# Rescheduling of the per-group maxima turns and the first-pass lead in the attention pipeline

A Trainium2 kernel in raw Bass, reviewed for correctness before it was run.

## The reference

~~~python
import numpy as np
import jax
import jax.numpy as jnp
def _softmax(x, axis=-1):
    return jax.nn.softmax(x, axis=axis)
def _gelu(x):
    return jax.nn.gelu(x, approximate=True)
def _silu(x):
    return jax.nn.silu(x)
def _sigmoid(x):
    return jax.nn.sigmoid(x)
def _layernorm(x, axis=-1, eps=1e-05):
    m = jnp.mean(x, axis=axis, keepdims=True)
    v = jnp.var(x, axis=axis, keepdims=True)
    return (x - m) / jnp.sqrt(v + eps)
def _scatter_add(tgt, idx, src, axis=0):
    return tgt.at[idx].add(src)
def _segment_sum(src, seg, n):
    return jax.ops.segment_sum(src, seg, n)
kernel_name = 'mk_seq_postln_d1_jaxref_r8_b17c87'
def setup_inputs(seed: int=0):
    np.random.seed(seed)
    _w = jnp.asarray
    def _L0_attn_setup():
        import jax, jax.numpy as jnp
        import numpy as np
        B, N, D = (8, 128, 512)
        H = 8
        HEAD_DIM = D // H
        E = HEAD_DIM // H
        key = jax.random.key(seed)
        ks = jax.random.split(key, 7)
        s = 0.02
        return {'x': jax.random.normal(ks[0], (B, N, D), dtype=jnp.float32), 'Wqk_w': jax.random.normal(ks[1], (2 * HEAD_DIM, D), dtype=jnp.float32) * s, 'Wqk_b': jnp.zeros((2 * HEAD_DIM,), dtype=jnp.float32), 'Wv_w': jax.random.normal(ks[2], (HEAD_DIM, D), dtype=jnp.float32) * s, 'Wv_b': jnp.zeros((HEAD_DIM,), dtype=jnp.float32), 'Wo_w': jax.random.normal(ks[3], (D, HEAD_DIM), dtype=jnp.float32) * s, 'Wo_b': jnp.zeros((D,), dtype=jnp.float32)}
    _L0_attn_in = _L0_attn_setup()
    def _L0_ffn_setup():
        import jax, jax.numpy as jnp
        import numpy as np
        H = 512
        I = 1792
        G = 128
        def dequant(q, s, g=G):
            O, In = q.shape
            return (q.reshape(O, In // g, g).astype(s.dtype) * s[:, :, None]).reshape(O, In)
        key = jax.random.key(seed)
        ks = jax.random.split(key, 7)
        x = jax.random.normal(ks[0], (2, 256, H), dtype=jnp.float32)
        def mk_qlinear(kq, ksc, out_d, in_d):
            q = jax.random.randint(kq, (out_d, in_d), -8, 8, dtype=jnp.int32)
            s = jax.random.uniform(ksc, (out_d, in_d // G), dtype=jnp.float32, minval=0.005, maxval=0.02)
            return (q, s)
        gate_q, gate_s = mk_qlinear(ks[1], ks[2], I, H)
        up_q, up_s = mk_qlinear(ks[3], ks[4], I, H)
        down_q, down_s = mk_qlinear(ks[5], ks[6], H, I)
        return {'x': x, 'gate_q': gate_q, 'gate_s': gate_s, 'up_q': up_q, 'up_s': up_s, 'down_q': down_q, 'down_s': down_s}
    _L0_ffn_in = _L0_ffn_setup()
    _d = {'L0_attn_x': _L0_attn_in['x'], 'L0_attn_Wqk_w': _L0_attn_in['Wqk_w'], 'L0_attn_Wqk_b': _L0_attn_in['Wqk_b'], 'L0_attn_Wv_w': _L0_attn_in['Wv_w'], 'L0_attn_Wv_b': _L0_attn_in['Wv_b'], 'L0_attn_Wo_w': _L0_attn_in['Wo_w'], 'L0_attn_Wo_b': _L0_attn_in['Wo_b'], 'L0_ffn_gate_q': _L0_ffn_in['gate_q'], 'L0_ffn_gate_s': _L0_ffn_in['gate_s'], 'L0_ffn_up_q': _L0_ffn_in['up_q'], 'L0_ffn_up_s': _L0_ffn_in['up_s'], 'L0_ffn_down_q': _L0_ffn_in['down_q'], 'L0_ffn_down_s': _L0_ffn_in['down_s']}
    _x0 = _d['L0_attn_x']
    _d['L0_attn_x'] = jax.random.normal(jax.random.fold_in(jax.random.key(seed), 1), (2, 1024, 512), dtype=_x0.dtype)
    del _x0
    return _d
def reference(L0_attn_x, L0_attn_Wqk_w, L0_attn_Wqk_b, L0_attn_Wv_w, L0_attn_Wv_b, L0_attn_Wo_w, L0_attn_Wo_b, L0_ffn_gate_q, L0_ffn_gate_s, L0_ffn_up_q, L0_ffn_up_s, L0_ffn_down_q, L0_ffn_down_s):
    def _L0_attn_ref(x, Wqk_w, Wqk_b, Wv_w, Wv_b, Wo_w, Wo_b):
        import jax, jax.numpy as jnp
        import numpy as np
        B, N, D = (8, 128, 512)
        H = 8
        HEAD_DIM = D // H
        E = HEAD_DIM // H
        b, n, _ = x.shape
        qk = (x @ Wqk_w.T + Wqk_b).reshape(b, n, H, E, 2)
        q = jnp.transpose(qk[..., 0], (0, 2, 1, 3))
        k = jnp.transpose(qk[..., 1], (0, 2, 1, 3))
        v = (x @ Wv_w.T + Wv_b).reshape(b, n, H, E)
        v = jnp.transpose(v, (0, 2, 1, 3))
        scores = jnp.einsum('bhqd,bhkd->bhqk', q, k)
        attn = jax.nn.softmax(scores, axis=-1) / jnp.asarray(HEAD_DIM ** 0.5, x.dtype)
        out = jnp.einsum('bhsl,bhlv->bhsv', attn, v)
        out = jnp.transpose(out, (0, 2, 1, 3)).reshape(b, n, H * E)
        return out @ Wo_w.T + Wo_b
    def _L0_ffn_ref(x, gate_q, gate_s, up_q, up_s, down_q, down_s):
        import jax, jax.numpy as jnp
        import numpy as np
        H = 512
        I = 1792
        G = 128
        def dequant(q, s, g=G):
            O, In = q.shape
            return (q.reshape(O, In // g, g).astype(s.dtype) * s[:, :, None]).reshape(O, In)
        Wg = dequant(gate_q, gate_s)
        Wu = dequant(up_q, up_s)
        Wd = dequant(down_q, down_s)
        gate_score = jax.nn.silu(jnp.einsum('bsh,ih->bsi', x, Wg))
        intermediate = gate_score * jnp.einsum('bsh,ih->bsi', x, Wu)
        return jnp.einsum('bsi,hi->bsh', intermediate, Wd)
    x = L0_attn_x
    x = _layernorm(x + _L0_attn_ref(x, L0_attn_Wqk_w, L0_attn_Wqk_b, L0_attn_Wv_w, L0_attn_Wv_b, L0_attn_Wo_w, L0_attn_Wo_b), axis=-1)
    x = _layernorm(x + _L0_ffn_ref(x, L0_ffn_gate_q, L0_ffn_gate_s, L0_ffn_up_q, L0_ffn_up_s, L0_ffn_down_q, L0_ffn_down_s), axis=-1)
    return x
_drawn_inputs = setup_inputs
def setup_inputs(seed=0):
    import zlib
    import numpy as np
    out = dict(_drawn_inputs(seed))
    spreads = {'L0_attn_Wqk_b': (0.0, 0.8), 'L0_attn_Wv_b': (0.0, 0.8), 'L0_attn_Wo_b': (0.0, 0.1)}
    factors = {'L0_attn_Wqk_w': 8.0, 'L0_attn_Wv_w': 8.0, 'L0_attn_Wo_w': 8.0}
    for name, (base, spread) in spreads.items():
        noise = np.random.default_rng([zlib.crc32(name.encode()), seed]).standard_normal(out[name].shape)
        drawn = base * np.exp(spread * noise) if base else spread * noise
        out[name] = jnp.asarray(drawn.astype(out[name].dtype))
    for name, factor in factors.items():
        out[name] = (out[name] * factor).astype(out[name].dtype)
    return out
~~~

## The kernel before

This version passed the check below.

Parts that the change does not touch are left out, as marked.

~~~python
from contextlib import ExitStack
import numpy as np
import concourse.bass as bass
from concourse import mybir
ALU = mybir.AluOpType
ACT = mybir.ActivationFunctionType
F32 = mybir.dt.float32
F16 = mybir.dt.float16
I32 = mybir.dt.int32
AX = mybir.AxisListType
P = 128
B, N, D = 2, 1024, 512
T = B * N
H, E = 8, 8
HD = H * E
I = 1792
C = D // P
G = I // P
TB = 512
NB = T // TB
BT = TB // P
KT = N // P
TH = H // 2
ROWS = P // 2
MROW = 4 * E
PARTS = 4 * (1 + N // TB)
VC = 32
HG = 4
NG = H // HG
STEPS = NG * KT
ALL = NB * STEPS
FG = HG * BT * 2
FIRST = NB * NG * FG
AHEAD = FG + 14
TILES = NB * G
LAG = 3
EARLY = 4
NM = 6
HELD = 4
LOW = 8
ROWS_D = G + 1
TINY = 2.0 ** -62
EPS = 1e-5
MINUS_ONES = float(np.array([0xBC00BC00], np.uint32).view(np.float32)[0])
def build(nc, x, xT, wqkT, bqk, wvT, bv, woT, bo, gq, gs, uq, us, dq, ds, ds_next, spread, out):
    ctx = ExitStack()
    with ctx:
        def sb(name, shape, dt):
            return ctx.enter_context(nc.sbuf_tensor(name, shape, dt))
        def sem(name):
            return ctx.enter_context(nc.semaphore(name))
        stack = [sb(f"stack{b}", [P, 2 * TH * N], F16) for b in range(B)]
        qs = [stack[b][:, 0:TH * N].rearrange("p (k t n) -> p k t n", k=N // TB, t=TH) for b in range(B)]
        ks = [stack[b][:, TH * N:].rearrange("p (t n) -> p t n", t=TH) for b in range(B)]
        mparts = stack[1][:, 0:2 * NM * TB].rearrange("p (s k n) -> p s k n", s=2, k=NM)
        wd = sb("wd", [P, G, D], F16)
        pick = sb("pick", [P, 2, 2, TH, P], F16)
        kbias = sb("kbias", [P, 1], F32)
        tops = sb("tops", [P, 3], F32)
        row = sb("row", [P, 4], F32)
        unit = sb("unit", [P, B], F32)
        gamma = sb("gamma", [P, B], F32)
        arena = sb("arena", [P, NB, C * TB], F32)
        xt = [arena[:, k, :].rearrange("p (c n) -> p c n", c=C) for k in range(2)]
        vst = [arena[:, 2 + b, :].rearrange("p (k h v) -> p k h v", k=KT, h=H) for b in range(B)]
        x1t = [arena[:, k, :].bitcast(F16).rearrange("p (t m n) -> p t m n", t=BT, n=P) for k in range(NB)]
        x1v = [arena[:, k, :].bitcast(F16).rearrange("p (t s c n) -> p s c t n", t=BT, s=2, c=C) for k in range(NB)]
        x1 = sb("x1", [P, T // P, D], F32)
        qkf = x1[:, 8:10, :].rearrange("p a n -> p (a n)")
        high, low = [x1[:, 12 + i, :].bitcast(F16) for i in range(2)]
        vtmp = x1[:, 15, :]
        wg = sb("wg", [P, C, I], F16)
        wu = sb("wu", [P, C, I], F16)
        pbuf = sb("pbuf", [P, 4, 2 * TB], F32)
        sg = [pbuf[:, 0, k * TB:(k + 1) * TB] for k in range(2)]
        wob = sb("wob", [P, BT, D], F32)
        split = sb("split", [P, BT, 2, D], F16)
        wqk_s = sb("wqk_s", [P, C, 2 * HD], F32)
        bo_s = wqk_s[:, :, :].rearrange("p c n -> p (c n)")
        wv_s = sb("wv_s", [P, C, HD], F32)
        wo_s = sb("wo_s", [2 * HD, D], F32)
        bqk_s = sb("bqk_s", [P, 1], F32)
        bv_s = sb("bv_s", [P, 1], F32)
        rows_low = stack[0][:, :].bitcast(F32).rearrange("p (g n) -> p g n", n=D)
        rows_high = pbuf[:, 1:4, :].rearrange("p a (g n) -> p (a g) n", n=D)
        SPAN = ROWS_D * D // P
        both = rows_low[:, 4, 0:2 * SPAN]
        own_s, next_s = [both[:, k * SPAN:(k + 1) * SPAN] for k in range(2)]
        tiny = rows_low[:, 5, 0:2 * SPAN]
        down_s = rows_low[:, 6, 0:SPAN]
        first_row = bo_s
        last_row, last_wd = [wob[:, k, :] for k in range(2)]
        scales = sb("scales", [P, 2 * G * C], F32)
        gs_s, us_s = [scales[:, k * G * C:(k + 1) * G * C].rearrange("p (g c) -> p g c", g=G) for k in range(2)]
        small = sb("small", [P, 2 * G * C], F32)
        ratio = sb("ratio", [P, 2 * G * C], F32)
        gr, ur = [ratio[:, k * G * C:(k + 1) * G * C].rearrange("p (g c) -> p g c", g=G) for k in range(2)]
        ident = sb("ident", [P, P], F32)
        absb = sb("absb", [P, 1], F32)
# ... lines 100 to 117 left out
        ps = ctx.enter_context(nc.psum_tensor("ps", [P, 8, TB], F32))
        bank = [ps[:, k, :] for k in range(8)]
        AVB = 6
        VTB = (3, 2)
        gbank, ubank = (bank[4], bank[7]), (bank[5], bank[6])
        RING = (4, 5, 7)
# ... lines 124 to 169 left out
        s_mxc = sem("maxima_combined")
        s_msp = sem("maxima_split")
        s_mrow = sem("max_parts_ready")
        s_mld = [sem(f"max_rows_in_stack{g}") for g in range(NG)]
        s_scf = sem("scores_full")
        s_exp = sem("exp_done")
        s_av = sem("av_step_done")
        s_ave = sem("av_evacuated")
        s_rec = sem("denominators_inverted")
        s_add = sem("attention_added")
        s_bn = sem("ln_stats_of_tile")
        s_st = sem("ln_mean_variance_ready")
        s_ve = sem("ln_variance_plus_eps")
        s_rstd = sem("ln_inverse_ready")
        s_x1 = sem("x1_ready")
        s_hi = sem("x1_high_ready")
        s_lo = sem("x1_low_ready")
        s_x1t = [sem(f"x1t_turned{u}") for u in range(NB)]
        s_raw = sem("scales_guarded")
        s_ratio = sem("scale_ratios_ready")
        s_gf = [sem(f"gate_group_full{k}") for k in range(2)]
        s_gs = [sem(f"gate_group_scaled{k}") for k in range(2)]
        s_uf = [sem(f"up_group_full{k}") for k in range(2)]
        s_us = [sem(f"up_group_scaled{k}") for k in range(2)]
        s_mh = sem("inner_high_ready")
        s_ml = sem("inner_low_ready")
        s_df = [sem(f"down_group_full{k}") for k in range(BT)]
        s_dr = [sem(f"down_group_scaled{k}") for k in range(BT)]
        s_tr = sem("results_added_by_pool")
        s_resid = sem("residual_scaled")
        s_first = sem("first_down_row_loaded")
        s_lastw = sem("last_tile_weights_and_row_scaled")
        s_neg = sem("last_means_negated")
        s_cent = sem("last_tiles_centred_by_act")
        s_cent3 = sem("last_tile_centred_by_dve")
        s_resa = sem("last_results_by_act")
        s_res = sem("result_ready")
        s_out = sem("output_stored")
        block = ctx.enter_context(nc.Block())
        def firsts_at(n, pair):
            m = AHEAD + 4 * n + 2 * pair
            return range(m, min(m + 2, FIRST))
        def ring_uses_at(n, pair):
            uses = [("first", m) for m in firsts_at(n, pair)]
            if (n, pair) in TOPS_AT:
                uses.append((TOPS_AT[n, pair], 1))
            return uses
        TOPS_AT = {(2, 1): "tops"}
        before = [("first", n) for n in range(AHEAD)]
        before.insert(FG + 6, ("M", 0))
        ring_order = before + [use for n in range(ALL) for pair in range(2) for use in ring_uses_at(n, pair)]
        ring_index = {use: i for i, use in enumerate(ring_order)}
        def ring_bank(*use):
            return bank[RING[ring_index[use] % 3]]
        def ring_count(*use):
            return ring_index[use] + 1
        def wait_ring_read(engine, kind, n):
            if kind == "first":
                engine.wait_ge(s_rr, n + 1)
            elif kind == "tops":
                engine.wait_ge(s_row, 6)
            else:
                engine.wait_ge(s_m0, 1)
        def turns_at(n, pair):
            if pair == 0:
                return []
            f, r = divmod(n + 3, KT)
            if r == 0 and f < NB * NG:
                return [("M", f, 0)]
            f, r = divmod(n - 9, KT)
            if r == 0 and 0 <= f < LASTF:
                return [("avT", f, 0)]
            r = n - STEPS
            if r == 2:
                return [("attT", 0, 0)]
            if r in WO_AT:
                return [("wo", 0, WO_AT.index(r))]
            return []
        WO_AT = (3, 4)
        LASTF = NB * NG - 2
        DRAIN = ALL - 11
        ASIDE = {DRAIN: ("attT", 1, 0), DRAIN + 1: ("wo", 1, 0), DRAIN + 3: ("wo", 1, 1), DRAIN + 4: ("avT", LASTF, 0),
                 DRAIN + 6: ("attT", 2, 0), DRAIN + 7: ("wo", 2, 0), DRAIN + 9: ("wo", 2, 1)}
        aside = list(ASIDE.values())
        copied = [use for use in aside for _ in range({"avT": 0, "attT": 1, "wo": 2}[use[0]])]
        copy_count = {use: i + 1 for i, use in enumerate(copied)}
        def aside_bank(*use):
            return 4 if use[0] == "wo" else 7
        def before_in_bank(*use):
            return [other for other in aside[:aside.index(use)] if aside_bank(*other) == aside_bank(*use)][-1:]
        def aside_at(n, pair):
            return [ASIDE[n]] if pair and n in ASIDE else []
        tail = [("avT", NB * NG - 1, 0), ("attT", NB - 1, 0), ("wo", NB - 1, 0), ("wo", NB - 1, 1)]
        def in_shared_banks():
            order = []
            for n in range(ALL):
                for pair in range(2):
                    order += [("scores", n, pair)] + turns_at(n, pair)
            return order + tail
        shared = in_shared_banks()
        shared_index = {use: i for i, use in enumerate(shared)}
        all_turns = [use for n in range(ALL) for use in aside_at(n, 1) + turns_at(n, 1)] + tail
        turn_count = {use: i + 1 for i, use in enumerate(all_turns)}
        out_count = {use: i + 1 for i, use in enumerate(use for use in all_turns if use[0] != "avT" and use not in aside)}
        def wait_aside_read(engine, use):
            if use[0] == "avT":
                engine.wait_ge(s_norm, use[1] + 1)
            else:
                engine.wait_ge(s_aside, copy_count[use])
        def wait_attT(engine, u):
            if ("attT", u, 0) in copy_count:
                engine.wait_ge(s_aside, copy_count["attT", u, 0])
            else:
                engine.wait_ge(s_read, out_count["attT", u, 0])
        def shared_banks(*use):
            return 2 * ((shared_index[use] + 1) % 2)
        def wait_shared_read(engine, kind, n, k):
            if kind == "scores":
                engine.wait_ge(s_exp, 2 * n + k + 1)
            elif kind == "avT":
                engine.wait_ge(s_norm, n + 1)
            else:
                engine.wait_ge(s_read, out_count[kind, n, k])
        placed = [use for t in range(TH) for use in ((1, 0, t), (0, 0, t), (1, 1, t))]
        def put_bank(n):
            return bank[(0, 1, AVB)[n] if n < 3 else (AVB, 3)[(n - 3) % 2]]
        def half_slots(kind, part):
            return slice(part, part + 3, 2) if kind == 0 else slice(2 * part, 2 * part + 2)
        def place_rows(engine, jj):
            for kind in range(2):
                for part in range(2):
                    for slot in range(4)[half_slots(kind, part)]:
                        r, at = ROWS * jj + E * slot, kind * HD + jj * HD // 2
                        src = (high, low)[part][at:at + HD // 2, :]
                        if kind:
                            engine.dma_start(ks[1][r:r + E, :, :], src).then_inc(s_stk1[jj], 16)
                            continue
                        for k in range(N // TB):
                            engine.dma_start(qs[1][r:r + E, k, :, :], src[:, k * TB:(k + 1) * TB])\
                                .then_inc(s_stk1[jj], 16)
        def first_unit(n):
            u, r = divmod(n, H * BT * 2)
            g, r = divmod(r, FG)
            tt, r = divmod(r, BT * 4)
            qt, r = divmod(r, 4)
            half, jj = divmod(r, 2)
            return u, g, tt, qt, half, jj
        def slots_of_periods():
            slots, ended, t = {}, {}, 0
            last = {0: [[], [], [], [tail[0]]], 1: [[tail[1]], [], [tail[2]], []], 2: [[tail[3]], [], [], []]}
            for p in range(2 * TILES):
                slots[p] = [[("tail", *use) for use in uses] for uses in last.get(p, [[]] * C)]
                if p >= HELD and t < TILES and t + LAG <= p:
                    two = t + LAG < p and t % G < G - 1
                    downs = [("down", t + i, k) for i in range(1 + two) for k in range(BT)]
                    slots[p] = [downs[k * (1 + two):(k + 1) * (1 + two)] for k in range(BT)]
                    t += 1 + two
                    if t % G == 0:
                        ended[t // G - 1] = p
            return slots, ended
        slots, ended = slots_of_periods()
        PERIODS = max(p for p in slots if any(slots[p])) + 1
        IN_DRAIN = {("gate", 0, 0), ("up", 0, 0)}
        LAST_ORDER = (0, 1, 2, 3)
        STATS_AT = {1: 5, 2: 12, 3: 19}
        RESULT_AT = (26, 34, 48)
        RESIDUAL_AT = (26, 27, 33, 34, 35, 40, 41, 42, 43, 44)
        LAST_ROW_AT = 49
        LAST_BLOCK = (NB - 1) * G
# ... lines 339 to 343 left out
        def down_row(i):
            return rows_low[:, i, :] if i < LOW else rows_high[:, i - LOW, :]
        @block.sync
        def _(sp):
# ... lines 348 to 369 left out
            def max_rows(f):
                u, g = divmod(f, NG)
                if f:
                    sp.wait_ge(s_read, out_count["M", f, 0])
                else:
                    sp.wait_ge(s_m0, 1)
                sp.wait_ge(s_rf, ring_count("first", (f + 1) * FG - 1))
                b, k = divmod(u, N // TB)
                for jj in range(2):
                    r = ROWS * jj + MROW
# ... lines 380 to 401 left out
            def turn_x1(u):
                for t in range(BT):
# ... lines 404 to 406 left out
                    sp.dma_start_transpose(x1t[u][:, t, :, :], split[:, t, :, :].rearrange("p s d -> p (s d)"))\
                        .then_inc(s_x1t[u], 16)
            for f in range(4, NB * NG):
                max_rows(f)
                if f == 5:
                    sp.wait_ge(s_scf, 2 * ALL // B)
                    sp.dma_start(own_s, ds).then_inc(s_ds, 16)
                    sp.dma_start(next_s, ds_next).then_inc(s_ds, 16)
# ... lines 415 to 420 left out
            sp.dma_start(rows_low[:, 0:LOW, :], spread[1:LOW + 1, :].partition_broadcast(P)).then_inc(s_rows[0], 16)
            sp.wait_ge(s_av, 2 * ALL)
            sp.dma_start(rows_high[:, 0:G - LOW, :], spread[LOW + 1:ROWS_D, :].partition_broadcast(P)).then_inc(s_rows[1], 16)
            for u in range(1, NB):
# ... lines 425 to 439 left out
        def _(pool):
# ... lines 441 to 501 left out
            def load_weights(f):
                pool.wait_ge(s_mld[f % NG], 16 * 2 * (f // NG + 1))
                if f == 2:
                    for c in range(C):
# ... lines 506 to 536 left out
            def add_bias(b):
# ... lines 538 to 540 left out
                nc.gpsimd.tensor_tensor(half, half, bo_s.unsqueeze(1).to_broadcast([P, N // P, D]), ALU.add)\
                  .then_inc(s_xb, 1)
            for f in range(2, NB * NG):
                split_max(f)
                if f == 2:
# ... lines 546 to 568 left out
            def scale_residual(k, j):
# ... lines 570 to 574 left out
                x1_t = x1[:, BT * (NB - 1) + k, :]
                nc.gpsimd.tensor_tensor(x1_t, x1_t, down_row(j - 1) if j else first_row, ALU.mult).then_inc(s_resid, 1)
            def last_tile():
                pool.wait_ge(s_rows[1], 16)
# ... lines 579 to 608 left out
        def _(act):
            def project_qk(b, k):
                if b == 0:
                    act.wait_ge(s_top, k + 1)
                else:
                    act.wait_ge(s_proj, (4, 6)[k])
                if b and k == 0:
# ... lines 616 to 618 left out
            def project_v(b):
                act.wait_ge(s_proj, (3, 5)[b])
                if b:
                    act.wait_ge(s_vt, b)
                else:
                    act.wait_ge(s_wv, 32)
                nc.scalar.activation(vtmp, bank[2], ACT.Identity, bias=bv_s[:]).then_inc(s_projr, 1)
# ... lines 626 to 637 left out
            def keep(n):
                kind, k, t = placed[n]
                act.wait_ge(s_put, n + 1)
                if kind:
                    nc.scalar.activation(ks[0][:, t, k * TB:(k + 1) * TB], put_bank(n), ACT.Identity,
                                         bias=kbias[:]).then_inc(s_kept, 1)
                else:
                    nc.scalar.activation(qs[0][:, k, t, :], put_bank(n), ACT.Copy).then_inc(s_kept, 1)
            def exps(n, pair):
# ... lines 647 to 652 left out
                nc.scalar.activation(pbuf[:, pi % 4, :].rearrange("p (a n) -> p a n", a=2), ps[:, at:at + 2, :], ACT.Exp,
                                     scale=gamma[:, n // (ALL // B):n // (ALL // B) + 1]).then_inc(s_exp, 1)
            def av_out(f):
                act.wait_ge(s_av, 2 * (f + 1) * KT)
                if f >= 2:
                    act.wait_ge(s_of, turn_count["avT", f - 2, 0])
# ... lines 659 to 663 left out
            def max_out(f):
                act.wait_ge(s_of, turn_count["M", f, 0])
                if f >= 2:
                    act.wait_ge(s_mld[f % NG], 16 * 2 * (f // NG))
                src = bank[shared_banks("M", f, 0)][0:3 * HG * BT, :].bitcast(F16)[:, 0:P]
                nc.scalar.activation(mrows[:, f % 2, :], src, ACT.Copy).then_inc(s_read, 1)
# ... lines 670 to 706 left out
            project_qk(1, 1)
            for n in range(ALL):
                for pair in range(2):
                    exps(n, pair)
                    if pair and n and n % KT == 0:
                        av_out(n // KT - 1)
                    for use in turns_at(n, pair):
                        turn_out(*use)
            nc.scalar.activation(warm[:], mhalf[:, 0:1], ACT.Silu)
            av_out(NB * NG - 1)
            act.wait_ge(s_ratio, 1)
            act.wait_ge(s_av, 2 * ALL)
            def scale_gate(t, c):
                if ("gate", t, c) in IN_DRAIN:
# ... lines 721 to 734 left out
            def slot(p, k):
                for what, *args in slots[p][k]:
                    if what == "tail":
                        turn_out(*args)
            for p in range(PERIODS):
# ... lines 740 to 763 left out
            def scale_result(k):
                x1_t = x1[:, (NB - 1) * BT + k, :]
                act.wait_ge(s_rstd, 2 * NB + min(k, 2))
                if k < 2:
                    act.wait_ge(s_cent, k + 1)
                else:
                    act.wait_ge(s_cent3, 1)
                nc.scalar.activation(x1_t, x1_t, ACT.Copy, scale=rstd[:, k:k + 1]).then_inc(s_resa, 1)
# ... lines 772 to 779 left out
        def _(pe):
# ... lines 781 to 810 left out
            def turn_tops(b, dst):
# ... lines 812 to 814 left out
                for own in range(2):
                    for kind in range(2):
                        at = HD * (kind != own)
                        mm = nc.tensor.matmul(dst[own * HD:(own + 1) * HD, at:at + HD], tops[:, 2:3].to_broadcast([P, HD]),
                                              ident[:, kind * HD:(kind + 1) * HD], start=True, stop=True)
                mm.then_inc(s_rf if b else s_turned, 1)
            def put(n):
                kind, k, t = placed[n]
                if n == 0:
# ... lines 824 to 834 left out
            def first_pass(n):
                u, g, tt, qt, half, jj = first_unit(n)
                b, k = divmod(u, N // TB)
                t = 2 * g + tt
                if b == 0 and k == 0 and qt == 0 and jj == 0:
# ... lines 840 to 852 left out
            def ring_use(kind, n):
# ... lines 854 to 858 left out
                elif kind == "tops":
                    turn_tops(n, ring_bank(kind, n))
                else:
                    turn_maxima(0, ring_bank("M", 0)).then_inc(s_rf, 1)
            def turn(kind, u, k):
                if (kind, u, k) in aside:
# ... lines 865 to 867 left out
                    at = aside_bank(kind, u, k)
                else:
                    i = shared_index[kind, u, k]
                    wait_shared_read(pe, *shared[i - 2])
# ... lines 872 to 879 left out
                elif kind == "attT":
                    pe.wait_ge(s_norm, NG * (u + 1))
                    for t in range(0, BT, 2):
                        mm = nc.tensor.transpose(dst[:, t * HD:(t + 2) * HD],
                                                 att[:, u, t:t + 2, :].rearrange("p t n -> p (t n)"), ident[:])
                else:
                    if k == 0:
                        pe.wait_ge(s_wo, 16)
# ... lines 888 to 893 left out
            def scores(n, pair):
                u, s = divmod(n, STEPS)
                g, kt = divmod(s, KT)
                b, k = divmod(u, N // TB)
                pi = 2 * n + pair
                if kt == 0 and pair == 0:
# ... lines 900 to 903 left out
                elif pi == 0:
                    pe.wait_ge(s_vc, 2 * B)
                    pe.wait_ge(s_kept, len(placed) - 1)
                    pe.wait_ge(s_kept1, 1)
                else:
                    pe.wait_ge(s_projr, 6)
                for j in range(2):
                    rows, t = slice(ROWS * j, ROWS * (j + 1)), 2 * g + pair
                    mm = nc.tensor.matmul(bank[at + j], ks[b][rows, t, kt * P:(kt + 1) * P],
                                          qs[b][rows, k, t, :], start=True, stop=True)
                mm.then_inc(s_scf, 1)
            def av_whole(n):
                u, s = divmod(n, STEPS)
                g, kt = divmod(s, KT)
                pe.wait_ge(s_exp, 2 * n + 2)
                if kt == 0:
                    pe.wait_ge(s_ave, n // KT)
                for j in range(HG):
                    mm = nc.tensor.matmul(bank[AVB][j * VC:(j + 1) * VC, :], vst[u * TB // N][:, kt, g * HG + j, :],
                                          pbuf[:, (2 * n + j // 2) % 4, (j % 2) * TB:(j % 2 + 1) * TB],
                                          start=(kt == 0), stop=(kt == KT - 1), skip_group_check=True)
                mm.then_inc(s_av, 2)
            def av(n, half):
                u, s = divmod(n, STEPS)
                g, kt = divmod(s, KT)
                b = u * TB // N
                pe.wait_ge(s_exp, 2 * n + 2)
                if n == 0:
                    pe.wait_ge(s_vc, 2 * B)
                if kt == 0 and n:
                    pe.wait_ge(s_ave, n // KT)
                lo, hi = half * TB // 2, (half + 1) * TB // 2
                for j in range(HG):
                    mm = nc.tensor.matmul(bank[AVB][j * VC:(j + 1) * VC, lo:hi], vst[b][:, kt, g * HG + j, :],
                                          pbuf[:, (2 * n + j // 2) % 4, (j % 2) * TB + lo:(j % 2) * TB + hi],
                                          start=(kt == 0 and half == 0), stop=(kt == KT - 1), skip_group_check=True)
                mm.then_inc(s_av, 1)
            def gate(t, c):
                blk, i = divmod(t, G)
                if t >= 2 or c:
                    pe.wait_ge(s_gs[t % 2], C * (t // 2) + c)
                for a in range(2):
                    mm = nc.tensor.matmul(gbank[t % 2], wg[:, c, i * P:(i + 1) * P], x1v[blk][:, a, c, :, :],
                                          start=(c == 0 and a == 0), stop=(a == 1), skip_group_check=True)
                mm.then_inc(s_gf[t % 2], 1)
            def up(t, c):
                blk, i = divmod(t, G)
                if t >= 2 or c:
                    pe.wait_ge(s_us[t % 2], C * (t // 2) + c)
                elif t == 1:
                    pe.wait_ge(s_ave, NB * NG)
                for a in range(2):
                    mm = nc.tensor.matmul(ubank[t % 2], wu[:, c, i * P:(i + 1) * P], x1v[blk][:, a, c, :, :],
                                          start=(c == 0 and a == 0), stop=(a == 1), skip_group_check=True)
                mm.then_inc(s_uf[t % 2], 1)
            def piece(p):
                p[0](*p[1:])
            pe.wait_ge(s_still, 1)
            for _ in range(10):
                nc.tensor.matmul(bank[7], still[:, 0:P], still[:], start=True, stop=True)
            pe.wait_ge(s_wqk, 16)
            pieces = projections(0)
            turn_v = pieces.pop()
            for n, p in enumerate(pieces):
                if n == 2 * C:
                    pe.wait_ge(s_wv, 32)
                piece(p)
            for n in range(3):
                put(n)
            second = projections(1)
            later = {1: [(put, 3)], 3: [turn_v], 5: [(put, 4)], 7: [(put, 5)], 9: [(put, 6)], 11: [second[0]],
                     13: [(put, 7)], 15: [second[1]], 17: [second[2]], 19: [(put, 8)], 21: [second[3]], 23: [second[4]],
                     25: [(put, 9)], 27: [second[5]], 29: [second[6]], 31: [(put, 10)], 33: [second[7]], 35: [second[9]],
                     37: [(put, 11)], 40: [second[10]], 42: [second[8]], 44: [second[11]], 46: [second[12]]}
            for n, use in enumerate(before):
                ring_use(*use)
                for p in later.get(n, []):
                    piece(p)
            for n in range(DRAIN):
                after_group_start = n % KT == 1
                for pair in range(2):
                    firsts_ahead = n and pair == 0 and turns_at(n - 1, 1)
                    if firsts_ahead:
                        for use in ring_uses_at(n, pair):
                            ring_use(*use)
                    scores(n, pair)
                    if after_group_start and pair:
                        av(n - 1, 0)
                    if not firsts_ahead:
                        for use in ring_uses_at(n, pair):
                            ring_use(*use)
                    for use in turns_at(n, pair):
                        turn(*use)
                    if n and (pair or not after_group_start):
                        av(n - 1, pair)
            for n in range(DRAIN, ALL):
                scores(n, 0)
                for use in aside_at(n, 1):
                    turn(*use)
                scores(n, 1)
                for use in turns_at(n, 1):
                    turn(*use)
                av_whole(n - 1)
            pe.wait_ge(s_aside, len(copied))
            pe.wait_ge(s_gu, 16 * 2 * C)
            pe.wait_ge(s_x1t[0], 16 * BT)
            gate(0, 0)
            up(0, 0)
            av_whole(ALL - 1)
            def down(t, k):
                blk, i = divmod(t, G)
                if t == 0 and k == 0:
                    pe.wait_ge(s_dq, 32)
                    pe.wait_ge(s_read, len(out_count))
                if t:
                    pe.wait_ge(s_dr[k], scaled_count(t - 1, k))
                if t == TILES - 1:
                    if k == 0:
                        pe.wait_ge(s_us[t % 2], C * (t // 2 + 1))
                        pe.wait_ge(s_lastw, 2)
                    nc.tensor.matmul(bank[k], sg[t % 2][:, k * P:(k + 1) * P], last_wd, start=False, stop=True,
                                     skip_group_check=True).then_inc(s_df[k], 1)
                    return
                if k == 0:
                    pe.wait_ge(s_ml, t + 1)
                for a in range(2):
                    mm = nc.tensor.matmul(bank[k], mparts[:, a, t % NM, k * P:(k + 1) * P], wd[:, i, :],
                                          start=(i == 0 and a == 0), stop=(a == 1), skip_group_check=True)
                mm.then_inc(s_df[k], 1)
            def slot(p, k):
                for what, *args in slots[p][k]:
                    if what == "tail":
                        turn(*args)
                    else:
                        down(*args)
            pe.wait_ge(s_norm, LASTF + 1)
            for p in range(PERIODS):
                if p < TILES and p % G == 0:
                    pe.wait_ge(s_x1t[p // G], 16 * BT)
                for k, (group, c) in enumerate(((gate, 0), (up, 0), (gate, 1), (up, 1))):
                    if p < TILES and (group.__name__, p, c) not in IN_DRAIN:
                        group(p, c)
                    if 1 <= p <= TILES and (group.__name__, p - 1, c + 2) not in IN_DRAIN:
                        group(p - 1, c + 2)
                    slot(p, k)
        @block.vector
        def _(dve):
# ... lines 1051 to 1059 left out
            def row_maxima(b, k):
                if b:
                    dve.wait_ge(s_projr, (4, 6)[k])
                    src = qkf[:, k * TB:(k + 1) * TB]
                else:
                    dve.wait_ge(s_proj, k + 1)
                    src = bank[k]
# ... lines 1067 to 1075 left out
            def scale_row(b):
                if b:
                    dve.wait_ge(s_rf, ring_count("tops", 1))
                else:
                    dve.wait_ge(s_turned, 1)
                at = ring_bank("tops", 1) if b else bank[3]
                src = at[:, 0:P].rearrange("p (a n) -> p a n", a=2)
                nc.vector.tensor_reduce(row[:, 0:2], src, AX.X, ALU.max).then_inc(s_row, 1)
# ... lines 1084 to 1102 left out
            def reduce(n):
                u, g, tt, qt, half, jj = first_unit(n)
                f, qh = NG * u + g, (2 * jj + tt) * BT + qt
                dve.wait_ge(s_rf, ring_count("first", n))
                nc.vector.tensor_reduce(mxh[:, f % 2, qh, half:half + 1], ring_bank("first", n), AX.X, ALU.max)\
                  .then_inc(s_rr, 1)
            def combine(f):
                wait_ring_read(dve, "first", (f + 1) * FG - 1)
                if f == 2:
                    dve.wait_ge(s_rf, ring_count("M", 0))
# ... lines 1113 to 1116 left out
            def normalise(f):
                dve.wait_ge(s_of, turn_count["avT", f, 0])
                u, g = divmod(f, NG)
                at = aside_bank("avT", f, 0) if f == LASTF else shared_banks("avT", f, 0)
                src = bank[at].rearrange("p (t h v) -> p t h v", t=BT, h=HG)
                nc.vector.reciprocal(rec[:], src[:, :, :, E]).then_inc(s_rec, 1)
# ... lines 1123 to 1126 left out
            def attention_stats(u, t):
                if 0 < u < NB - 1:
                    dve.wait_ge(s_aside, copy_count["wo", u, t // 2] - 1 + t % 2)
                else:
                    dve.wait_ge(s_add, (BT if u else 0) + t + 1)
                nc.vector.bn_stats(st[:, t, :], x1[:, u * BT + t, :]).then_inc(s_bn, 1)
            def mean_variance(n):
# ... lines 1134 to 1187 left out
            def first(n):
                reduce(n)
                if (n + 1) % FG == 0:
                    combine(n // FG)
            for n, use in enumerate(before):
                if use[0] == "first":
                    first(use[1])
                if n == 38:
                    row_maxima(1, 0)
            for n in range(ALL):
                if n == 1:
                    row_maxima(1, 1)
                    combine_tops(1)
                for pair in range(2):
                    for kind, m in ring_uses_at(n, pair):
                        if kind == "first":
                            first(m)
                        else:
                            scale_row(1)
                    for kind, f, _ in turns_at(n, pair):
                        if kind == "avT":
                            normalise(f)
# ... lines 1210 to 1241 left out
            def down_out(t, k):
                blk, i = divmod(t, G)
                if t == TILES - 1:
                    return
# ... lines 1246 to 1253 left out
                if i == G - 1:
                    dst = wob[:, k, :]
                    if blk == 0:
                        dve.wait_ge(s_add, 2 * BT)
                    else:
                        dve.wait_ge(s_tr, BT * (blk - 1) + k + 1)
                if t == TILES - 2:
# ... lines 1261 to 1270 left out
            def slot(p, k):
                for what, *args in slots[p][k]:
                    if what == "tail":
                        if args[0] == "avT":
                            normalise(args[1])
                    else:
                        down_out(*args)
            for p in range(PERIODS):
# ... lines 1279 to 1315 left out
def kernel(L0_attn_x, L0_attn_Wqk_w, L0_attn_Wqk_b, L0_attn_Wv_w, L0_attn_Wv_b, L0_attn_Wo_w, L0_attn_Wo_b,
# ... lines 1317 to 1346 left out
    args = [nc.dram_tensor(name, a.shape, mybir.dt.from_np(a.dtype), kind="ExternalInput").ap()
            for name, a in arrays.items()]
    out = nc.dram_tensor("out", (T // P, P, D), F32, kind="ExternalOutput").ap()
    spread = nc.dram_tensor("down_ratios", (ROWS_D, D), F32).ap()
# ... lines 1351 to 1354 left out
~~~

## The change

The change moves the turn that transposes each group's score maxima from the second half of step `8f - 3` to the first half of step `8f - 2`. The lead of first passes drops from `FG + 14` to `FG + 12`, so less work precedes the main loop while the maxima are still complete when they are turned. The later pieces of the second projection move up to fit the shorter preamble. In the half step after a maxima turn, first passes go ahead of the scores, so the PE has work while the shared banks are being read.

~~~diff
--- before.py
+++ after.py
@@ -30,9 +30,9 @@
 STEPS = NG * KT
 ALL = NB * STEPS
 FG = HG * BT * 2
 FIRST = NB * NG * FG
-AHEAD = FG + 14
+AHEAD = FG + 12
 TILES = NB * G
 LAG = 3
 EARLY = 4
 NM = 6
@@ -231,12 +231,10 @@
             else:
                 engine.wait_ge(s_m0, 1)
         def turns_at(n, pair):
             if pair == 0:
-                return []
-            f, r = divmod(n + 3, KT)
-            if r == 0 and f < NB * NG:
-                return [("M", f, 0)]
+                f, r = divmod(n + 2, KT)
+                return [("M", f, 0)] if r == 0 and f < NB * NG else []
             f, r = divmod(n - 9, KT)
             if r == 0 and 0 <= f < LASTF:
                 return [("avT", f, 0)]
             r = n - STEPS
@@ -267,9 +265,9 @@
                     order += [("scores", n, pair)] + turns_at(n, pair)
             return order + tail
         shared = in_shared_banks()
         shared_index = {use: i for i, use in enumerate(shared)}
-        all_turns = [use for n in range(ALL) for use in aside_at(n, 1) + turns_at(n, 1)] + tail
+        all_turns = [use for n in range(ALL) for use in turns_at(n, 0) + aside_at(n, 1) + turns_at(n, 1)] + tail
         turn_count = {use: i + 1 for i, use in enumerate(all_turns)}
         out_count = {use: i + 1 for i, use in enumerate(use for use in all_turns if use[0] != "avT" and use not in aside)}
         def wait_aside_read(engine, use):
             if use[0] == "avT":
@@ -973,17 +971,17 @@
             second = projections(1)
             later = {1: [(put, 3)], 3: [turn_v], 5: [(put, 4)], 7: [(put, 5)], 9: [(put, 6)], 11: [second[0]],
                      13: [(put, 7)], 15: [second[1]], 17: [second[2]], 19: [(put, 8)], 21: [second[3]], 23: [second[4]],
                      25: [(put, 9)], 27: [second[5]], 29: [second[6]], 31: [(put, 10)], 33: [second[7]], 35: [second[9]],
-                     37: [(put, 11)], 40: [second[10]], 42: [second[8]], 44: [second[11]], 46: [second[12]]}
+                     37: [(put, 11)], 39: [second[10]], 41: [second[8]], 43: [second[11]], 44: [second[12]]}
             for n, use in enumerate(before):
                 ring_use(*use)
                 for p in later.get(n, []):
                     piece(p)
             for n in range(DRAIN):
                 after_group_start = n % KT == 1
                 for pair in range(2):
-                    firsts_ahead = n and pair == 0 and turns_at(n - 1, 1)
+                    firsts_ahead = turns_at(n, 0) if pair else n and turns_at(n - 1, 1)
                     if firsts_ahead:
                         for use in ring_uses_at(n, pair):
                             ring_use(*use)
                     scores(n, pair)
~~~

## The check

The check is the build for the chip, then a run in the instruction-level simulator with its race detector on. The run must end, and the outputs must be finite and agree with the reference within bounds. The ways it can end:

A. it passes
B. a data race: two accesses to the same memory (SBUF, PSUM or DRAM) that nothing orders, a PSUM bank conflict among them
C. a semaphore race: a wait that different increments can meet, or an increment or clear that is not ordered with a wait and can change what the wait sees
D. deadlock or hang: instructions wait on each other for ever, whether the build finds the cycle, the simulator stops, or the run times out
E. NaN or inf turns up in an output or on the way
F. wrong values: finite, but they differ from the reference by more than the check allows
G. a read of memory that was never written or still holds another tile's data, or an access out of bounds
H. the build refuses the kernel: no space, an operand or instruction that the hardware rules do not allow, or a check of the builder such as low-precision accumulation
I. the chip stops the program with an error

## The review, before the run

**Maxima turns against the PE loops (least trusted).** `turns_at(n, 0)` now returns `("M", f, 0)` when `n + 2 == 8f` and `f < 8`. This gives n = 6, 14, 22, 30, 38, 46 and 54 for f = 1..7. `DRAIN = ALL - 11` is 53.

The PE's first loop, `for n in range(DRAIN)`, covers f = 1..6 through `for use in turns_at(n, pair)`. The second loop, `for n in range(DRAIN, ALL)`, issues `scores(n, 0)`, `aside_at(n, 1)`, `scores(n, 1)`, `turns_at(n, 1)` and `av_whole(n - 1)`. It never visits `turns_at(n, 0)`. Before the change M7 sat at (53, 1), which that loop did issue. Now it sits at (54, 0), and the PE never issues it.

Every other table still contains it: `shared`, `all_turns`, `turn_count`, `out_count` and ACT's loop over `turns_at(n, pair)`.

**Counts on `s_of`.**
- Turns before step 53: M1..M6, avT0..5, attT0 and two wo of block 0, which is 15.
- Table values: attT1 = 16, M7 = 17, wo(1,0) = 18, wo(1,1) = 19.
- The PE actually reaches 16 at attT1, 17 at wo(1,0) in step 54, and 18 only at wo(1,1) in step 56.

**Consequences.**
- At (54, 0) ACT runs `max_out(7)`. Its wait for 17 is met by wo(1,0). It copies old scores of (53, 1) from the shared bank, reinterpreted as fp16, and increments `s_read` to 10.
- That increment releases `scores(55, 0)` and `max_rows(7)`, so wrong maxima enter the stack.
- ACT's loop handles no asides and Pool cannot read PSUM, so DVE copies them. The copy of wo(1,0) should wait for `s_of` >= 18; the line is hidden, but `normalise` uses the same `turn_count` convention.
- At step 56 the PE wants wo(1,1), also in bank 4. `before_in_bank` names wo(1,0), and `wait_aside_read` waits on `s_aside` for its two copies.
- DVE waits for the increment that only wo(1,1) gives, and the PE waits for DVE before issuing wo(1,1). This is a closed cycle, the unsatisfiable set of semaphore waits that the Trainium skill's "Debugging Trainium Hangs" lists first among causes.

**What may show earlier.** Low halves of fp32 scores read as fp16 have an all-ones exponent about once in 32. The 48 × 64 low halves copied by `max_out(7)` will probably include NaN or inf, and `scores(56, 0)` may use them before the PE blocks. If the simulator rejects non-finite intermediates, that would be reported first. The check names finite outputs, and no output is complete at the hang.

**Races around the missing turn.** ACT's stray read follows `exps(53, 1)`, which orders it after the PE write. `scores(55, 0)` waits for M7's entry in `s_read`. No unordered access was found there.

**First-pass lead: safe.** Firsts issued by (8f-2, 0) reach 44 + 4(8f-2) + 2 = 32f + 38, the same count as before at (8f-3, 1). The group needs 32f + 32. Firsts 254 and 255 fall at (52, 1), so all 256 are issued before the drain loop.

**Preamble: safe.** `before` has 45 entries with M0 still at index 38, and the last key of `later` is 44, so no piece is dropped. The pieces keep their relative order, and DVE's `n == 38` test still fires.

**Shared-bank parity for f = 1..6: safe.** PE order scores(n,0), M, scores(n,1) matches `in_shared_banks`, and each use waits for the read of `shared[i - 2]`.

**Ring order: safe.** Issuing firsts ahead of `scores(n, 1)` does not permute ring uses. `ring_order` and DVE walk the same (n, pair) sequence, tops at (2, 1) included.

**Turn order inside a step: safe for n < 53.** No step there has both an M and another turn, so the new `all_turns` concatenation agrees with PE issue order.

**Shapes, dtypes and allocation.** No tensor, operand or dtype changes, so no build refusal is expected.

Chances: A 2%, B 3%, C 2%, D 66%, E 18%, F 5%, G 2%, H 1%, I 1%.

Forecast: D.

## The result

The version produced NaN or inf.

~~~text
NonfiniteError: ps has 102 nan elements, 1.66015625%
~~~

## The repair

A later version passed the same check. Against the failing version:

~~~diff
--- before.py
+++ after.py
@@ -990,19 +990,19 @@
                     if not firsts_ahead:
                         for use in ring_uses_at(n, pair):
                             ring_use(*use)
                     for use in turns_at(n, pair):
                         turn(*use)
                     if n and (pair or not after_group_start):
                         av(n - 1, pair)
             for n in range(DRAIN, ALL):
                 scores(n, 0)
-                for use in aside_at(n, 1):
+                for use in turns_at(n, 0) + aside_at(n, 1):
                     turn(*use)
                 scores(n, 1)
                 for use in turns_at(n, 1):
                     turn(*use)
                 av_whole(n - 1)
             pe.wait_ge(s_aside, len(copied))
             pe.wait_ge(s_gu, 16 * 2 * C)
             pe.wait_ge(s_x1t[0], 16 * BT)
             gate(0, 0)
~~~

## Why

**The fault.** The change moves the maxima turn of group f from the second half of step 8f − 3 to the first half of step 8f − 2. In `turns_at`, the line `return [("M", f, 0)] if r == 0 and f < NB * NG else []` now answers for `pair == 0`. For f = 7 that is n = 54.

`DRAIN = ALL - 11` is 53, so n = 54 belongs to PE's second loop, `for n in range(DRAIN, ALL)`. That loop issues `scores(n, 0)`, `aside_at(n, 1)`, `scores(n, 1)`, `turns_at(n, 1)` and `av_whole(n - 1)`. It never asks for `turns_at(n, 0)`, so PE never issues turn M7.

The old position, (53, 1), was covered by that loop's `turns_at(n, 1)`. The tables (`shared`, `all_turns`, `turn_count`, `out_count`) and ACT's loop still contain M7.

**How the message arises.**
- Before step 53 PE issues M1..M6, avT0..avT5, attT0 and two `wo` turns, which is 15 turns. attT1 in step 53 is the 16th, and the table gives M7 number 17.
- In step 54 PE issues `wo(1,0)` as its 17th turn. On ACT, after `exps(54, 0)`, `max_out(7)` waits at `act.wait_ge(s_of, turn_count["M", f, 0])`, and `wo(1,0)` satisfies it.
- In `shared`, M7 takes the bank of the entry two before it, `scores(53, 1)`. Without the turn, that bank still holds those fp32 scores.
- `max_out` reads `[0:3 * HG * BT, :].bitcast(F16)[:, 0:P]`, which is 48 partitions by 128 fp16 values, or 6144 elements. 102 / 6144 is exactly 1.66015625%, so the message fits this operand.
- Half of those elements, 3072, are low halves of fp32 numbers. If their bits were uniform, 1 in 32 would have an all-ones exponent, about 96. The high halves would need an enormous score to do so. 102 agrees with this.

The message names `ps`, so the NaN was found in the values read from PSUM, before they could reach the stack or an exponential.

**The repair.** Its one line, `for use in turns_at(n, 0) + aside_at(n, 1):`, makes PE issue M7 after `scores(54, 0)` and before `wo(1,0)`. That is the order in which `all_turns` counts the turns and in which `shared` alternates the banks. Wait 17 is then met by M7 itself and the bank holds fp16 maxima. This cures the fault: the missing producer is restored, and no check is relaxed.

`AHEAD = FG + 12`, the new keys of `later`, `firsts_ahead` and the new `all_turns` line all stand in the version that passed. They are not at fault. The `all_turns` line merely states an order that PE's drain loop did not follow.

**Not settled.** By the printed waits a hang would have followed, but this was not run. PE's count of turns stays one short of the table. In code order the tail has avT7, then attT3.
- DVE's `normalise(7)` waits for the count of avT7, which PE reaches only with attT3.
- Before it issues attT3, PE waits at `pe.wait_ge(s_norm, NG * (u + 1))`, that is, for `normalise(7)`.

The review's earlier cycle at step 56 depends on waits that are left out above. The message gives neither an instruction nor a step, so the place is inferred from the operand's size and the counts.

## On a chip

Yes: from the code, ACT would copy old scores, NaN patterns included, into `mrows` as maxima and so release `max_rows(7)`, which loads the stack, and the turn count, one short for good, would leave DVE and PE waiting for each other. The Trainium skill's "Debugging Trainium Hangs" names an unsatisfiable set of waits as a usual cause of a hang; no run on a chip is shown.

## The review in hindsight

The review found the cause exactly: PE's drain loop "never visits `turns_at(n, 0)`", so M7 at (54, 0) is not issued while ACT still expects it. It also had the false release by `wo(1,0)`, the old scores of (53, 1) in the bank and the 1-in-32 rate. It chose D all the same and gave E 18%.

The step that went wrong is "The check names finite outputs, and no output is complete at the hang." This assumed that only finished outputs are tested, although a non-finite value on the way counts as well.

The review did say that a non-finite intermediate "would be reported first", but only "If the simulator rejects non-finite intermediates"; outcome E, with "on the way", settles that condition. Its "`scores(56, 0)` may use them before the PE blocks" names a later use, where the copy by `max_out(7)` was enough. Its own trace has ACT reading the bank once `wo(1,0)` is done in step 54, while PE blocks only in step 56. Finishing its arithmetic, 48 × 64 / 32 = 96 expected non-finite patterns, would have replaced "probably" with near certainty.

## What to carry to other kernels

When a schedule entry moves to another slot, list every loop that issues or consumes from that schedule, the drain and tail loops above all, and check that each visits the new slot for the last trip index. A producer dropped on one engine does not always hang first: with counting semaphores the next increment can satisfy the orphaned wait, and the consumer then reads old contents. Once a cause is found, order its consequences in time, and work out what an old fp32 bank looks like through an fp16 view: if the low bits are spread about evenly, about one low half in 32 is NaN or inf.
